# A change to a kernel

A Trainium2 kernel in raw Bass. Each change is traced through the code before it is run; then its result is given, and at the end why.

## The inputs

From the reference program:

~~~python
kernel_name = 'mk_prb_d1_jaxref_r8_4b669b'
~~~

The reference program's inputs, by name, type and shape:

~~~text
L0_attn_x: float32 [16, 512, 128]
L0_attn_W_qkv: float32 [128, 3072]
L0_attn_b_qkv: float32 [3072]
L0_attn_W_out: float32 [1024, 128]
L0_attn_b_out: float32 [128]
L0_ffn_wqkv: float32 [2, 128, 1536]
L0_ffn_q_scale: float32 [2, 64]
L0_ffn_k_scale: float32 [2, 64]
L0_ffn_wo: float32 [2, 512, 128]
L0_ffn_ln_g: float32 [2, 128]
L0_ffn_ln_b: float32 [2, 128]
L0_ffn_w1: float32 [2, 128, 682]
L0_ffn_b1: float32 [2, 682]
L0_ffn_w2: float32 [2, 341, 128]
L0_ffn_b2: float32 [2, 128]
~~~

## The kernel

This version passes the check below. Parts that the changes do not touch are left out, as marked.

~~~python
import itertools
import numpy as np
from contextlib import ExitStack
import concourse.bass as bass
from concourse import mybir
F32 = mybir.dt.float32
F32R = mybir.dt.float32r
BF16 = mybir.dt.bfloat16
ALU = mybir.AluOpType
ACT = mybir.ActivationFunctionType
AX = mybir.AxisListType
BATCH, SEQ, DIM = 16, 512, 128
P = 128
TILES = SEQ // P
HEAD = 64
HEADS = 16
PAIRS = HEADS * HEAD // P
WINDOW = 64
DEPTH = 2
LHEADS = 8
LPAIRS = LHEADS * HEAD // P
INNER = LHEADS * HEAD
HID = int(DIM * 4 * 2 / 3)
HID_CHUNKS = [(c, min(P, HID - c)) for c in range(0, HID, P)]
BAND = P + WINDOW
BLOCK = WINDOW
BLOCKS = SEQ // BLOCK
QK_SCALE = 8.0
EPS = 1e-5
MASK_ROW = 16000.0
MASK_CAUSAL = -5.0
MASK_BAND = -float(2.0 ** 110)
CAUSAL_AT = [0, 512, 1024, 896]
CAUSAL_USES = [(0, 512, [(0, 0)]), (512, 512, [(1, 0), (3, 384)]), (1024, 256, [(2, 0)])]
MAX_USES = [[(0, 0), (1, P)], [(2, 0)], [(3, 0)]]
A_ROUND = [("a_proj", 1), ("a_st", 0), ("a_ot", -1), ("a_max", 1), ("a_out", -1), ("a_pv", 0, 0),
           ("a_neg", 1), ("a_pv", 0, 1)]
F_ROUND = [("f_st", 0), ("f_max", 1), ("f_ot", -1), ("f_pv", 0, 0), ("f_neg", 1), ("f_pv", 0, 1)]
F_FRONT = [("f_q", 0), ("f_k", 0), ("f_v", 0), ("f_q", 1), ("f_qt", 0), ("f_k", 1), ("f_kt", 0), ("f_v", 1),
           ("f_q", 2), ("f_qt", 1), ("f_k", 2), ("f_kt", 1), ("f_v", 2), ("f_q", 3), ("f_qt", 2), ("f_k", 3), ("f_kt", 2),
           ("f_v", 3), ("f_qt", 3), ("f_kt", 3)]
RING = 8
def both(us):
    return [("pe", u, (), (2 * k, 2 * k + 1), ()) for k, u in enumerate(us)]
STEPS = {
    "norm": [("sp", 4.0, (), (), ()), ("dve", 2.0, (0,), (), ()), ("pool", 1.0, (1,), (), ()), ("dve", 1.4, (2,), (), ())],
    "xt": [("pe", 0.52, (), (0,), ()), ("act", 0.65, (0,), (), ()), ("dve", 0.75, (1,), (), (0,))],
    "a_proj": [("pe", 0.8, (), (0,), ()), ("pe", 0.74, (), (1,), ()), ("act", 0.72, (0,), (), (0,)), ("act", 0.72, (1,), (), (1,))],
    "a_v": [("pe", 0.86, (), (0,), ()), ("act", 0.62, (0,), (), (0,))],
    "a_max": both([0.22, 0.18, 0.24]) + [("dve", us, (b // 2,), (), (b,)) for b, us in enumerate((0.74, 0.74, 0.52, 0.52, 0.62, 0.62))],
    "a_neg": [("pe", 0.23, (), (0,), ()), ("act", 0.62, (0,), (), (0,))],
    "a_st": both([1.28, 1.28, 0.64]) + [("act", us, (b // 2,), (), (b,)) for b, us in enumerate((0.72, 0.6, 0.6, 0.6, 0.4, 0.4))],
    "a_pv": [("pe", 1.22, (), (0,), ()), ("dve", 0.65, (0,), (), (0,))],
    "a_ot": [("pe", 0.46, (), (0,), ()), ("act", 0.74, (0,), (), (0,))],
    "a_out": [("pe", 0.89, (), (0,), ()), ("dve", 0.74, (0,), (), (0,))],
    "f_first": [("pe", 0.52, (), (0,), ()), ("act", 1.25, (0,), (), (0,))],
    "f_q": [("pe", 0.89, (), (0,), ()), ("act", 0.62, (0,), (), ()), ("dve", 1.55, (1,), (), (0,)), ("dve", 0.7, (), (), ()),
            ("dve", 0.7, (), (), ()), ("pool", 2.45, (3,), (), ()), ("pool", 1.05, (4,), (), ())],
    "f_k": [("pe", 0.89, (), (0,), ()), ("act", 0.62, (0,), (), ()), ("dve", 1.55, (1,), (), (0,)), ("dve", 0.7, (), (), ()),
            ("pool", 2.3, (3,), (), ()), ("pool", 1.25, (2,), (), ()), ("pool", 1.05, (5,), (), ())],
    "f_v": [("pe", 0.87, (), (0,), ()), ("act", 1.8, (0,), (), (0,))],
    "f_qt": [("pe", 0.45, (), (0,), ()), ("act", 0.62, (0,), (), (0,))],
    "f_kt": [("pe", 0.45, (), (0,), ()), ("act", 0.62, (0,), (), (0,))],
    "f_max": both([0.2, 0.18]) + [("dve", 0.67, (b // 2,), (), (b,)) for b in range(4)],
    "f_neg": [("pe", 0.25, (), (0,), ()), ("act", 0.62, (0,), (), (0,))],
    "f_st": both([1.5]) + [("act", 0.62, (0,), (), (b,)) for b in range(2)],
    "f_pv": [("pe", 0.64, (), (0,), ()), ("dve", 0.65, (0,), (), (0,))],
    "f_ot": [("pe", 0.46, (), (0,), ()), ("act", 0.62, (0,), (), (0,))],
    "f_wo": [("pe", 3.45, (), (0,), ()), ("dve", 1.45, (0,), (), (0,))],
    "f_mean": [("pe", 0.87, (), (0,), ()), ("act", 1.25, (0,), (), (0,))],
    "f_var": [("pe", 0.9, (), (0,), ()), ("dve", 0.15, (0,), (), (0,)), ("pool", 0.95, (1,), (), ())],
    "f_rep": [("pe", 1.0, (), (0,), ()), ("dve", 0.8, (0,), (), (0,)), ("act", 0.75, (1,), (), ())],
    "f_gate": [("pe", 0.9, (), (k,), ()) for k in range(3)] + [("act", us, (k,), (), (k,)) for k, us in enumerate((2.0, 0.7, 0.6))],
    "f_up": [("pe", 0.9, (), (0,), ()), ("dve", 0.78, (0,), (), (0,))],
    "f_down": [("pe", 2.6, (), (0,), ()), ("dve", 1.55, (0,), (), (0,))],
    "out": [("pe", 1.82, (), (0,), ()), ("dve", 0.75, (0,), (), (0,))]}
TILING = {"a_max": "rows", "a_st": "rows", "f_max": "rows", "f_st": "rows", "a_pv": "columns", "f_pv": "columns"}
CHANGE = 0.09
HOP = {"pe": 0.15, "act": 0.1, "dve": 0.15, "pool": 0.2, "sp": 0.1}
def rounds(steps, pairs, layer=()):
    return [(step[0], *layer, r + step[1], *step[2:]) for r in range(-1, pairs + 1) for step in steps
            if 0 <= r + step[1] < pairs]
def attention_round(r):
    out = []
    for step in A_ROUND:
        task = (step[0], r + step[1], *step[2:])
        if 0 <= task[1] < PAIRS:
            out.append(task)
            if task[0] == "a_proj" and task[1] % 2 == 0:
                out.append(("a_v", task[1] // 2, 0))
            elif task[0] == "a_max" and task[1] % 2 == 0:
                out.append(("a_v", task[1] // 2, 1))
    return out
def layer_tasks(l):
    start = [("norm",), ("f_first",)] if l == 0 else []
    tail = [(kind, l) for kind in ("f_wo", "f_mean", "f_var", "f_rep", "f_gate")] + [("f_up", l, j) for j in range(len(HID_CHUNKS))]
    return start + [(kind, l, t) for kind, t in F_FRONT] + rounds(F_ROUND, LPAIRS, (l,)) + tail + [("f_down", l)] + \
        ([("out",)] if l == DEPTH - 1 else [])
ATTENTION = [("xt",)] + [task for r in range(-1, PAIRS + 1) for task in attention_round(r)]
A_FRONT = ("xt", "a_proj", "a_v", "a_max", "a_neg")
STREAMS = [layer_tasks(0), layer_tasks(1), [task for task in ATTENTION if task[0] in A_FRONT],
           [task for task in ATTENTION if task[0] not in A_FRONT]]
LAST_UP = len(HID_CHUNKS) - 1
def pair_before(i, kind, p, *rest):
    return [(i, (kind, p, *rest), 0) if p >= 0 else (i - 1, (kind, p + PAIRS, *rest), 0)]
# ... lines 106 to 123 left out
        first = [(i, ("f_first",) if at[0] == 0 else ("f_down", 0), 99)]
# ... lines 125 to 146 left out
def holds(kind, k):
    return {("f_q", 1): [("f_k", 3)], ("f_k", 1): [("f_q", 3)], ("f_q", 2): [("f_k", 5)], ("f_k", 2): [("f_q", 4)],
            ("f_q", 4): [("f_k", 6)], ("f_k", 5): [("f_q", 6)], ("f_q", 6): [("f_qt", 0)], ("f_k", 6): [("f_kt", 0)],
            ("a_st", 3): [("a_pv", 0)], ("f_st", 1): [("f_pv", 0)], ("a_ot", 1): [("a_out", 0)]}.get((kind, k), [])
LAST_OF = {kind: len(steps) - 1 for kind, steps in STEPS.items()}
CLAIMS = {kind: 1 + max((b for *_, claims, _ in steps for b in claims), default=-1) for kind, steps in STEPS.items()}
ON_PE = {kind: sum(us for engine, us, *_ in steps if engine == "pe") for kind, steps in STEPS.items()}
class Course:
    def __init__(self, idle, tiling, engines, slots, used, done, latest, at, before):
        self.tiling = tiling
        self.idle, self.engines, self.slots, self.used = idle, engines, slots, used
        self.done, self.latest, self.at, self.before = done, latest, at, before
# ... lines 159 to 167 left out
        for k, (engine, us, after, claims, freed) in enumerate(STEPS[task[0]]):
# ... lines 169 to 184 left out
    def after(self, i, task, at, idle, engines, ends, read):
        slots = list(self.slots)
        for slot, t in read:
            slots[slot] = t
        done = {**self.done, (i, task): ends}
        done.pop((i - 3, task), None)
        return Course(idle, TILING.get(task[0]) if ON_PE[task[0]] else self.tiling, engines, slots, self.used + CLAIMS[task[0]], done, {**self.latest, task[0]: ends}, at,
                      (self.before, (i, task)))
def least_idle(width, offsets, spread, weight):
    share = []
    for part in STREAMS:
# ... lines 196 to 226 left out
ORDER = least_idle(40, (0.0, 1.4, 1.1, 1.2), 0.2, 0.05)
PLACE = {event: k for k, event in enumerate(ORDER)}
assert len(PLACE) == len(ORDER) == BATCH * sum(len(part) for part in STREAMS)
def earlier(i, task, which):
    for k in range(PLACE[i, task] - 1, -1, -1):
        if which(ORDER[k][1]):
            return ORDER[k]
    return None, None
def before_it(i, task, other):
    return earlier(i, task, lambda t: t == other)[0]
def numbered(marks):
    return [(event, m) for event in ORDER for m in marks.get(event[1][0], ())]
class Signal:
    def __init__(self, sem, marks):
        self.sem = sem
        self.at = {name: k + 1 for k, name in enumerate(numbered(marks))}
    def now(self, i, task, mark):
        return self.at[(i, task), mark]
    def wait(self, engine, i, task, mark):
        if i is not None:
            engine.wait_ge(self.sem, self.now(i, task, mark))
class Ring:
    def __init__(self, banks, filled, read, marks):
        self.banks, self.filled, self.read = banks, filled, read
        n = len(banks)
        self.use = {name: (k % n, k // n + 1) for k, name in enumerate(numbered(marks))}
    def slot(self, i, task, mark):
        return self.use[(i, task), mark][0]
    def bank(self, i, task, mark):
        return self.banks[self.slot(i, task, mark)]
    def wait_filled(self, engine, i, task, mark):
        if i is not None:
            slot, n = self.use[(i, task), mark]
            engine.wait_ge(self.filled[slot], n)
    def wait_read(self, engine, i, task, mark):
        if i is not None:
            slot, n = self.use[(i, task), mark]
            engine.wait_ge(self.read[slot], n)
    def latest(self, i, task, uses):
        last = {}
        for other, mark in uses:
            j = before_it(i, task, other)
            slot, n = self.use[(j, other), mark]
            last[slot] = max(last.get(slot, 0), n)
        return last
    def wait_all_read(self, engine, i, task, uses):
        for slot, n in self.latest(i, task, uses).items():
            engine.wait_ge(self.read[slot], n)
    def claim(self, engine, i, task, mark, after=()):
        return self.claims(engine, i, task, [mark], after)[0]
    def claims(self, engine, i, task, marks, after=()):
        last = self.latest(i, task, after)
        for mark in marks:
            slot, n = self.use[(i, task), mark]
            last[slot] = max(last.get(slot, 0), n - 1)
        for slot, n in last.items():
            if n > 0:
                engine.wait_ge(self.read[slot], n)
        return [self.bank(i, task, mark) for mark in marks]
    def raise_filled(self, ins, i, task, mark):
        ins.then_inc(self.filled[self.slot(i, task, mark)], 1)
    def raise_read(self, ins, i, task, mark):
        ins.then_inc(self.read[self.slot(i, task, mark)], 1)
# ... lines 290 to 304 left out
def prenorm_attention_and_local_transformer(nc, x, W_qkv, b_qkv, W_out, b_out, wqkv, q_scale, k_scale,
                                            wo, ln_g, ln_b, w1, b1, w2, b2, rope, out):
    ctx = ExitStack()
    with ctx:
        def sb(name, shape, dt=F32):
            return ctx.enter_context(nc.sbuf_tensor(name, shape, dt))
        def sem(name):
            return ctx.enter_context(nc.semaphore(name))
        Wqkv = [sb(f"Wqkv_{s}", [P, 3 * HEADS * HEAD], F32R) for s in ("hi", "lo")]
        Wout = sb("Wout", [P, PAIRS, DIM])
        Lqkv = [sb(f"Lqkv{l}", [P, 3 * INNER]) for l in range(DEPTH)]
        Lwo = [sb(f"Lwo{l}", [P, LPAIRS, DIM]) for l in range(DEPTH)]
        Lw1 = [sb(f"Lw1{l}", [P, 2 * HID]) for l in range(DEPTH)]
        Lw2 = [sb(f"Lw2{l}", [P, len(HID_CHUNKS), DIM]) for l in range(DEPTH)]
        bqkv = sb("bqkv", [P, 3 * PAIRS])
        bout = sb("bout", [P, 1])
        lng, lnb = sb("lng", [P, DEPTH]), sb("lnb", [P, DEPTH])
        b1s = sb("b1s", [P, DEPTH, 2, len(HID_CHUNKS)])
        b2s = sb("b2s", [P, DEPTH])
        rope_t = sb("rope_t", [P, DEPTH, 4, TILES, HEAD])
        ident = sb("ident", [P, P])
        identb = sb("identb", [P, P], BF16)
        mask_row = sb("mask_row", [P, P], BF16)
        future_k = sb("future_k", [P, P], BF16)
        band = sb("band", [P, 2, BAND], BF16)
        row_of = sb("row_of", [P, 2, P], BF16)
        future = sb("future", [P, SEQ], BF16)
        later_k = sb("later_k", [P, P], BF16)
        ahead = sb("ahead", [P, SEQ], BF16)
        no_key = sb("no_key", [P, BLOCK], BF16)
        masked_last = sb("masked_last", [P, P], BF16)
        minus_first = sb("minus_first", [P, P], BF16)
        masked_first = sb("masked_first", [P, P], BF16)
        minus_half = sb("minus_half", [P, LHEADS])
        center = sb("center", [P, P])
        mean_of = sb("mean_of", [P, 2])
        x_res = sb("x_res", [P, TILES, DIM])
        x_rows = sb("x_rows", [P, TILES, DIM])
        xT = [sb(f"xT_{s}", [P, SEQ], F32R) for s in ("hi", "lo")]
        lT = sb("lT", [P, SEQ])
# ... lines 345 to 355 left out
        neg = [sb(f"neg{b}", [P, TILES, P], BF16) for b in range(2)]
        negT = [sb(f"negT{b}", [P, SEQ], BF16) for b in range(2)]
        probs = [sb(f"probs{b}", [P, 1280]) for b in range(2)]
        Oa = sb("Oa", [P, TILES, P])
        OaT = sb("OaT", [P, SEQ])
        rec_a = sb("rec_a", [P, TILES])
        aT = sb("aT", [P, SEQ])[:, :]
        aT_sum = sb("aT_sum", [P, SEQ])[:, :]
        Qf = [sb(f"Qf{l}", [P, LPAIRS, SEQ]) for l in range(DEPTH)]
        K_padded = [sb(f"Kf{l}", [P, BLOCK + LPAIRS * SEQ]) for l in range(DEPTH)]
        Kf = [part[:, BLOCK:].rearrange("p (c n) -> p c n", c=LPAIRS) for part in K_padded]
        Vf = [sb(f"Vf{l}", [P, TILES, LHEADS, HEAD + 1]) for l in range(DEPTH)]
        V_shifted = [sb(f"V_shifted{l}", [P, TILES, LHEADS, HEAD + 1]) for l in range(DEPTH)]
        negf = [sb(f"negf{b}", [P, TILES, P], BF16) for b in range(2)]
        negfT = [sb(f"negfT{b}", [P, SEQ], BF16) for b in range(2)]
        lprobs = [sb(f"lprobs{b}", [P, SEQ]) for b in range(2)]
        Of = sb("Of", [P, TILES, P])
        scales = Qf[1][:, 3, :].rearrange("p (l k d) -> p l k d", l=DEPTH, k=4)
        staging = [part[:, 0:3, :].rearrange("p c n -> p (c n)") for part in (Kf[1], Qf[1])]
        kn = sb("kn", [P, INNER])
        rec_f = sb("rec_f", [P, TILES])
        scratch = sb("scratch", [P, 4, SEQ])
        qn = sb("qn", [P, INNER])
        qkn = [qn[:, :], kn[:, :]]
        ss = [sb(f"ss{s}", [P, LHEADS]) for s in range(2)]
        ssc = sb("ssc", [P, LHEADS])
        rnorm = [sb(f"rnorm{s}", [P, LHEADS]) for s in range(2)]
        squares, turn_a, turn_b, turned = (scratch[:, k] for k in range(4))
        ff = sb("ff", [P, 3, SEQ])
        gate = [ff[:, j] for j in range(3)]
        squared, centred, scaled = (ff[:, j] for j in range(3))
        out_a = yT[:, :].rearrange("p (t d) -> p t d", t=TILES)
        OfT = Qf
        GLU = sb("GLU", [P, len(HID_CHUNKS), SEQ])
        below = GLU[:, 0, :].bitcast(BF16)[:, 0:SEQ]
        banks = [ctx.enter_context(nc.psum_tensor(f"bank{k}", [P, 512], F32)) for k in range(8)]
        psum = Ring(banks[0:RING], [sem(f"bank{k}_filled") for k in range(RING)],
                    [sem(f"bank{k}_read") for k in range(RING)], dict(
            a_proj="qk", a_v="v", a_neg="m", a_ot="o", a_out="u", f_first="h", f_q="q", f_k="k", f_v="v", f_qt="q", f_kt="k", f_neg="m", f_ot="o",
            f_wo="w", f_mean="c", f_var="v", f_rep="r", f_gate=(0, 1, 2), f_up="a", f_down="w", out="t", xt="x",
            a_max=[(u, j) for u in range(3) for j in range(2)], f_max=[(u, j) for u in range(2) for j in range(2)],
            a_st=[(u, j) for u in range(3) for j in range(2)], f_st=[(0, j) for j in range(2)],
            a_pv="v", f_pv="v"))
        xt_ready = Signal(sem("xt_ready"), dict(xt="x"))
        lt_ready = Signal(sem("lt_ready"), dict(f_rep="h"))
# ... lines 401 to 409 left out
        x_loaded, x_again, stored = (sem(name) for name in ("x_loaded", "x_again", "stored"))
        params, consts, tables, halved = (sem(name) for name in ("params", "consts", "tables", "halved"))
        whole = [sem(f"whole{k}") for k in range(2)]
        bias_in = sem("bias_in")
# ... lines 414 to 417 left out
        HALF = [slice(j * HEAD, (j + 1) * HEAD) for j in range(2)]
        heads = lambda ap: ap.rearrange("p (h d) -> p h d", d=HEAD)
        tiles_of = lambda ap: ap.rearrange("p (t n) -> p t n", t=TILES)
        block = ctx.enter_context(nc.Block())
        @block.sync
        def _(sp):
            count = 0
            def load(dst, row, done):
                sp.dma_start(dst, x[row].rearrange("a (t p) d -> p (a t) d", p=P)).then_inc(done, 16)
            def param(dst, src):
                nonlocal count
                sp.dma_start(dst, src, allow_slow_non_contiguous=True).then_inc(params, 16)
                count += 16
            def turn_tables(l):
                hh = HEAD // 2
                for kind in range(4):
                    sp.dma_start(rope_t[:, l, kind, :, :], rope[kind].rearrange("(t p) d -> p t d", p=P)).then_inc(rope_in[l], 16)
                for s, src in enumerate((q_scale, k_scale)):
                    for kind, at, n, frm in ((2 * s, 0, HEAD, 0), (2 * s + 1, 0, hh, hh), (2 * s + 1, hh, hh, 0)):
                        sp.dma_start(scales[:, l, kind, at:at + n],
                                     src[l:l + 1, frm:frm + n].broadcast_to([P, n])).then_inc(rope_in[l], 16)
            def weights(l):
                sp.dma_start(Lwo[l][:, :, :], wo[l].rearrange("(c p) n -> p c n", p=P)).then_inc(whole[l], 16)
                sp.dma_start(Lw1[l][:, :], w1[l]).then_inc(whole[l], 16)
                for j, (c, n) in enumerate(HID_CHUNKS):
                    sp.dma_start(Lw2[l][0:n, j, :], w2[l, c:c + n, :]).then_inc(whole[l], 16)
            load(x_res[:, :, :], slice(0, 1), x_loaded)
            sp.dma_start(Lqkv[0][:, :], wqkv[0]).then_inc(whole_qkv[0], 16)
            turn_tables(0)
            for k, part in enumerate(staging):
                sp.dma_start(part, W_qkv[:, k * PIECE:(k + 1) * PIECE]).then_inc(staged[k], 16)
            for j in range(PAIRS // 4):
                sp.dma_start(bqkv[:, 12 * j:12 * (j + 1)], b_qkv.rearrange("(c p) -> p c", p=P)[:, 12 * j:12 * (j + 1)],
                             allow_slow_non_contiguous=True).then_inc(bias_in, 16)
            sp.wait_ge(consts, CONSTS)
            for part in range(2):
                rows = slice(part * HEAD, (part + 1) * HEAD)
                for k in range(2):
                    of = slice(k * HEAD, (k + 1) * HEAD)
                    sp.dma_start(row_of[rows, k, :], mask_row[of, :]).then_inc(halved, 16)
                sp.dma_start(later_k[rows, :], future_k[HEAD:P, :]).then_inc(halved, 16)
                sp.dma_start(ahead[rows, :], below[0:BLOCK, :]).then_inc(halved, 16)
            for part in negf:
                sp.dma_start(part[BLOCK:P, :, :], part[0:BLOCK, :, :]).then_inc(halved, 16)
            weights(0)
            sp.dma_start(Wout[:, :, :], W_out.rearrange("(c p) n -> p c n", p=P)).then_inc(whole[0], 16)
            param(bout[:, :], b_out.rearrange("(p a) -> p a", a=1))
            param(lng[:, :], ln_g.rearrange("l p -> p l"))
            param(lnb[:, :], ln_b.rearrange("l p -> p l"))
            param(b2s[:, :], b2.rearrange("l p -> p l"))
            for l in range(DEPTH):
                for half in range(2):
                    for j, (c, m) in enumerate(HID_CHUNKS):
                        at = half * HID + c
                        param(b1s[0:m, l, half, j:j + 1], b1[l, at:at + m].rearrange("(p a) -> p a", a=1))
            assert count == PARAMS, count
            sp.dma_start(Lqkv[1][:, :], wqkv[1]).then_inc(whole_qkv[1], 16)
            turn_tables(1)
            weights(1)
            sp.sem_inc(stored, 16)
            psum.wait_filled(sp, 0, ("xt",), "x")
            load(x_res[:, :, :], slice(1, 2), x_loaded)
            for i in range(BATCH):
                psum.wait_read(sp, i - 1 if i else None, ("out",), "t")
                load(x_rows[:, :, :], slice(i, i + 1), x_again)
                if i + 2 < BATCH:
                    psum.wait_filled(sp, i + 1, ("xt",), "x")
                    load(x_res[:, :, :], slice(i + 2, i + 3), x_loaded)
                psum.wait_read(sp, i, ("out",), "t")
                sp.dma_start(out[slice(i, i + 1)].rearrange("a (t p) d -> p (a t) d", p=P), out_a).then_inc(stored, 16)
            sp.wait_ge(stored, 16 * BATCH + 16)
        @block.gpsimd
        def _(pool):
            g = nc.gpsimd
            made = [0]
            def const(ins):
                made[0] += 1
                ins.then_inc(consts, 1)
                pool.wait_ge(consts, made[0])
            def select(m, compare, fill, base, pattern, by_row):
                const(g.affine_select(out=m, in_=m, compare_op=compare, fill=fill, base=base, pattern=pattern,
                                      channel_multiplier=by_row))
            def make_early():
                const(g.memset(ident[:, :], 0.0))
                select(ident[:, :], ALU.not_equal, 1.0, 0, [[-1, P]], 1)
                const(g.memset(minus_half[:, :], -0.5))
                for r in resid:
                    const(g.memset(r[:, :], 0.0))
                assert made[0] == EARLY
            def make_rest():
                const(g.tensor_copy(identb[:, :], ident[:, :]))
                const(g.memset(mask_row[:, :], 0.0))
                select(mask_row[:, :], ALU.not_equal, MASK_ROW, 0, [[-1, P]], 1)
                const(g.memset(future[:, :], 0.0))
                select(future[:, SEQ - P:SEQ], ALU.is_ge, MASK_ROW * MASK_CAUSAL, 0, [[-1, P]], 1)
                const(g.memset(future_k[:, :], 0.0))
                select(future_k[:, :], ALU.is_ge, MASK_CAUSAL, 0, [[1, P]], -1)
                const(g.memset(band[:, :, :], 0.0))
                const(g.memset(band[:, 0, 0:WINDOW], MASK_BAND))
                select(band[:, :, :], ALU.is_ge, MASK_BAND, 0, [[0, 2], [1, BAND]], -1)
                select(band[:, :, :], ALU.is_ge, MASK_BAND, WINDOW, [[0, 2], [-1, BAND]], 1)
                const(g.memset(below, 0.0))
                select(below.rearrange("p (b n) -> p b n", n=BLOCK), ALU.is_ge, MASK_BAND, 0, [[0, BLOCKS], [1, BLOCK]], -1)
                const(g.memset(no_key[:, :], MASK_BAND))
                const(g.memset(masked_last[:, :], 0.0))
                for part in HALF:
                    select(masked_last[:, 0:HEAD], ALU.not_equal, MASK_ROW, -part.start, [[-1, HEAD]], 1)
                    select(masked_last[:, :], ALU.not_equal, -1.0, 1 - part.stop, [[0, P]], 1)
                for part in K_padded:
                    const(g.memset(part[:, 0:BLOCK], 0.0))
                for part in V_shifted:
                    const(g.memset(part[:, 0, :, :], 0.0))
                    const(g.memset(part[:, :, :, HEAD:HEAD + 1], 1.0))
                const(g.memset(minus_first[:, :], 0.0))
                const(g.memset(masked_first[:, :], 0.0))
                select(masked_first[:, 0:HEAD], ALU.not_equal, MASK_ROW, 0, [[-1, HEAD]], 1)
                select(masked_first[:, 0:HEAD], ALU.not_equal, MASK_ROW, -HEAD, [[-1, HEAD]], 1)
                for part in HALF:
                    for rows in (minus_first, masked_first):
                        const(g.memset(rows[part.start:part.start + 1, :], -1.0))
                for b in range(2):
                    const(g.memset(Va[b][:, :, :, HEAD:HEAD + 1], 1.0))
                for part in Vf:
                    const(g.memset(part[:, :, :, HEAD:HEAD + 1], 1.0))
                const(g.memset(center[:, :], -1.0 / DIM))
                select(center[:, :], ALU.not_equal, 1.0 - 1.0 / DIM, 0, [[-1, P]], 1)
                const(g.memset(mean_of[:, :], 1.0 / DIM))
                for b in range(2):
                    const(g.memset(neg[b][:, :, :], 0.0))
                    select(neg[b][:, :, :].rearrange("p t (j r) -> p (t j) r", j=2), ALU.is_ge, MASK_CAUSAL, 0, [[0, 2 * TILES], [-1, HEAD]], 1)
                    const(g.memset(negf[b][:, :, :], 0.0))
                    select(negf[b][:, :, :].rearrange("p t (j r) -> p (t j) r", j=2), ALU.is_ge, MASK_BAND, 0, [[0, 2 * TILES], [1, HEAD]], -1)
                assert made[0] == CONSTS, made[0]
            make_early()
            for i, task in ORDER:
                kind = task[0]
                if (i, task) == (0, ("f_first",)):
                    make_rest()
                if kind == "norm":
                    norm_ready.wait(pool, i, task, "e")
                    g.tensor_tensor(rstd[:, :], var_eps[:, :], minus_half[:, 0:TILES], ALU.pow).then_inc(rstd_ready.sem, 1)
# ... lines 559 to 581 left out
        def _(act):
            a = nc.scalar
            def alone(i, task, mark, dst, src, func=ACT.Copy, **kw):
                psum.wait_filled(act, i, task, mark)
                psum.raise_read(a.activation(dst, src, func, **kw), i, task, mark)
            for i, task in ORDER:
                kind = task[0]
                if kind == "xt":
                    if i == 0:
                        for k in range(WPIECES):
                            act.wait_ge(staged[k // 3], 16)
                            a.activation(Wqkv[0][:, k * SEQ:(k + 1) * SEQ], staging[k // 3][:, k % 3 * SEQ:(k % 3 + 1) * SEQ],
                                         ACT.Copy).then_inc(split_hi, 1)
                        act.wait_ge(bias_in, 16 * (PAIRS // 4))
                    other = ("a_proj", PAIRS - 1)
# ... lines 597 to 599 left out
                    psum.wait_filled(act, i, task, "x")
                    a.activation(xT[0][:, :], psum.bank(i, task, "x")[:, :], ACT.Copy).then_inc(xt_ready.sem, 1)
                elif kind == "a_proj":
                    p = task[1]
# ... lines 604 to 644 left out
                elif kind == "f_first":
# ... lines 646 to 648 left out
                    psum.wait_filled(act, i, task, "h")
                    a.activation(resid[0][HALF[0], 0:SEQ], psum.bank(i, task, "h")[HALF[0], :], ACT.Copy)
                    psum.raise_read(a.activation(resid[0][HALF[1], 1:SEQ + 1], psum.bank(i, task, "h")[HALF[1], :], ACT.Copy), i,
                                    task, "h")
                elif kind in ("f_q", "f_k"):
                    c = kind[2]
                    j0, t0 = earlier(i, task, lambda t: t[0] in ("f_q", "f_k"))
                    sums_ready.wait(act, j0, t0, j0 is not None and t0[0][2])
                    psum.wait_filled(act, i, task, c)
                    a.activation(squares, psum.bank(i, task, c)[:, :], ACT.Square).then_inc(squares_ready.sem, 1)
                elif kind == "f_v":
                    j0, t0 = earlier(i, task, lambda t: t == ("f_pv", task[1], LPAIRS - 1, 1))
                    psum.wait_filled(act, j0, t0, "v")
                    psum.wait_filled(act, i, task, "v")
                    _, l, t = task
                    bank = heads(psum.bank(i, task, "v"))
                    a.activation(V_shifted[l][HALF[1], t, :, 0:HEAD], bank[HALF[0]], ACT.Copy)
                    if t + 1 < TILES:
                        a.activation(V_shifted[l][HALF[0], t + 1, :, 0:HEAD], bank[HALF[1]], ACT.Copy)
                    psum.raise_read(a.activation(Vf[l][:, t, :, 0:HEAD], bank, ACT.Copy), i, task, "v")
                elif kind in ("f_qt", "f_kt"):
                    _, l, t = task
                    c = kind[2]
                    if i == 0 and l == 1 and t == 0:
                        act.wait_ge(split_lo, WPIECES)
                        act.wait_ge(tables, 4 * DEPTH)
                    j0, t0 = earlier(i, task, lambda t: t == ("f_wo", l))
                    psum.wait_filled(act, j0, t0, "w")
                    alone(i, task, c, (Qf if c == "q" else Kf)[l][:, :, t * P:(t + 1) * P],
                          psum.bank(i, task, c)[:, :].rearrange("p (c n) -> p c n", n=P))
                elif kind == "f_ot":
                    alone(i, task, "o", OfT[task[1]][:, task[2], :], psum.bank(i, task, "o")[:, :])
                elif kind == "f_mean":
                    j0, t0 = earlier(i, task, lambda t: t[0] == "f_up" and t[2] == LAST_UP)
                    psum.wait_read(act, j0, t0, "a")
                    psum.wait_filled(act, i, task, "c")
                    a.activation(centred, psum.bank(i, task, "c")[:, :], ACT.Copy)
                    psum.raise_read(a.activation(squared, psum.bank(i, task, "c")[:, :], ACT.Square), i, task, "c")
                elif kind == "f_rep":
# ... lines 688 to 702 left out
        def _(dve):
            v = nc.vector
            def turned_tables(l):
                dve.wait_ge(rope_in[l], 16 * 10)
                for kind in range(4):
                    v.tensor_tensor(rope_t[:, l, kind], rope_t[:, l, kind],
                                    scales[:, l, kind:kind + 1, :].broadcast_to([P, TILES, HEAD]), ALU.mult).then_inc(tables, 1)
                dve.wait_ge(tables, 4 * (l + 1))
# ... lines 711 to 726 left out
            for i, task in ORDER:
# ... lines 728 to 732 left out
                elif kind == "xt":
                    if i == 0:
# ... lines 735 to 739 left out
                        dve.wait_ge(split_lo, WPIECES)
                        dve.wait_ge(consts, CONSTS)
                    xt_ready.wait(dve, i, task, "x")
                    psum.raise_read(v.tensor_tensor(xT[1][:, :], psum.bank(i, task, "x")[:, :], xT[0][:, :].bitcast(F32),
# ... lines 744 to 757 left out
                elif kind == "f_max":
                    p = task[2]
                    if i == 0 and task == ("f_max", 0, 0):
                        dve.wait_ge(halved, HALVED)
                    j0, t0 = earlier(i, task, lambda t: t[0] == "f_neg" and t[2] % 2 == p % 2)
                    psum.wait_filled(dve, j0, t0, "m")
# ... lines 764 to 797 left out
                    def table(term, a, b):
                        return rope_t[:, l, 2 * s + term, t, a:b].unsqueeze(1).broadcast_to([P, LHEADS, b - a])
# ... lines 800 to 879 left out
        def _(pe):
            mm = nc.tensor.matmul
            pe.wait_ge(consts, EARLY)
            def product(dst, left, right):
                mm(dst, left[0], right[0], start=True, stop=False)
                mm(dst, left[1], right[0], start=False, stop=False)
                return mm(dst, left[0], right[1], start=False, stop=True)
            def transposes(i, task, mark, src, after=()):
                bank = psum.claim(pe, i, task, mark, after)
                for t in range(TILES):
                    ins = nc.tensor.transpose(bank[:, t * P:(t + 1) * P], src(t), ident[:, :])
                psum.raise_filled(ins, i, task, mark)
            def tile(t):
                return slice(t * P, (t + 1) * P)
            def leading(ap):
                return ap.bitcast(BF16).rearrange("p (n two) -> p n two", two=2)[:, :, 1]
            for i, task in ORDER:
# ... lines 897 to 918 left out
                elif kind == "a_max":
                    p = task[1]
                    psum.wait_all_read(pe, i, task, [(("a_proj", p), m) for m in "qk"])
                    Q, K = leading(Qa[p % 2][:, :]), leading(Ka[p % 2][:, :])
# ... lines 923 to 949 left out
                elif kind in ("a_neg", "f_neg"):
                    if i == 0 and task in (("a_neg", 0), ("f_neg", 0, 0)):
                        pe.wait_ge(consts, CONSTS)
                    src, other, u = (neg, "a_max", 2) if kind == "a_neg" else (negf, "f_max", 1)
                    bank = psum.claim(pe, i, task, "m", [((other, *task[1:]), (k, 1)) for k in range(u + 1)])[:, :].bitcast(BF16)
# ... lines 955 to 957 left out
                elif kind == "a_st":
                    p = task[1]
                    if p == 0 and i == 0:
                        pe.wait_ge(halved, HALVED)
                    after = [(("a_proj", p), "q"), (("a_proj", p), "k"), (("a_neg", p), "m")]
                    for u, (_, _, uses) in enumerate(CAUSAL_USES):
                        bank = psum.claims(pe, i, task, [(u, j) for j in range(2)], after if u == 0 else [])
                        for k, at in uses:
                            end = at + SEQ - k * P
                            queries = slice(k * P, SEQ)
                            for j in range(2):
                                mm(bank[j][:, at:end], Ka[p % 2][HALF[j], tile(k)], Qa[p % 2][HALF[j], queries],
                                   start=True, stop=False)
                            if k < TILES - 1:
                                for j in range(2):
                                    mm(bank[j][:, at + P:end], minus_first[HALF[j], :], negT[p % 2][HALF[j], (k + 1) * P:SEQ],
                                       start=False, stop=False)
                            for j in range(2):
                                mm(bank[j][:, at:at + P], masked_first[HALF[j], :], negT[p % 2][HALF[j], tile(k)],
                                   start=False, stop=False)
                            last = [mm(bank[j][:, at:at + P], row_of[HALF[j], 1, :], later_k[HALF[j], :],
                                       start=False, stop=True) for j in range(2)]
                        for j in range(2):
                            psum.raise_filled(last[j], i, task, (u, j))
                elif kind == "f_st":
                    _, l, p = task
                    if i == 0 and task == ("f_st", 0, 0):
                        pe.wait_ge(halved, HALVED)
                    after = [(("f_neg", l, p), "m")]
                    if p == 0:
                        after += [((f"f_{m}t", l, t), m) for t in range(TILES) for m in "qk"]
                    bank = psum.claims(pe, i, task, [(0, j) for j in range(2)], after)
                    for j in range(2):
                        mm(bank[j][:, :], row_of[HALF[j], 1, :], ahead[HALF[j], :], start=True, stop=False)
                    for j in range(2):
                        mm(bank[j][:, 0:BLOCK], row_of[HALF[j], 0, :], no_key[HALF[j], :], start=False, stop=False)
                    for b in range(BLOCKS):
                        keys = slice(p * SEQ + b * BLOCK, p * SEQ + (b + 2) * BLOCK)
                        queries = slice(b * BLOCK, (b + 1) * BLOCK)
                        for j in range(2):
                            mm(bank[j][:, queries], K_padded[l][HALF[j], keys], Qf[l][HALF[j], p, queries],
                               start=False, stop=False)
                    last = [mm(bank[j][:, :], masked_last[HALF[j], :], negfT[p % 2][HALF[j], :], start=False, stop=True)
                            for j in range(2)]
                    for j in range(2):
                        psum.raise_filled(last[j], i, task, (0, j))
                elif kind == "a_pv":
                    p, j = task[1], task[2]
                    bank = psum.claim(pe, i, task, "v", [(("a_v", p // 2, half), "v") for half in range(2)] +
                                      [(("a_st", p), (u, j)) for u in range(3)])
                    for t in range(TILES):
                        for k in range(t + 1):
                            at = CAUSAL_AT[k] + (t - k) * P
                            for part in HALF:
                                ins = mm(bank[part, t * (HEAD + 1):(t + 1) * (HEAD + 1)],
                                         probs[j][:, at + part.start:at + part.stop],
                                         Va[p // 2 % 2][:, k, 2 * (p % 2) + j, :], start=(k == 0), stop=(k == t))
                    psum.raise_filled(ins, i, task, "v")
                elif kind == "f_pv":
                    _, l, p, j = task
                    after = [(("f_st", l, p), (0, j))]
                    if p == 0 and j == 0:
                        after += [(("f_v", l, t), "v") for t in range(TILES)]
                    bank = psum.claim(pe, i, task, "v", after)
                    for b in range(BLOCKS):
                        t = b // 2
                        V = (Vf if b % 2 else V_shifted)[l]
                        ins = mm(bank[HALF[b % 2], t * (HEAD + 1):(t + 1) * (HEAD + 1)], lprobs[j][:, b * BLOCK:(b + 1) * BLOCK],
                                 V[:, t, 2 * p + j, :], start=True, stop=True)
                    psum.raise_filled(ins, i, task, "v")
                elif kind == "a_ot":
                    transposes(i, task, "o", lambda t: Oa[:, t, :], [(("a_pv", task[1], 1), "v")])
                elif kind == "f_ot":
                    transposes(i, task, "o", lambda t: Of[:, t, :], [(("f_pv", task[1], task[2], 1), "v")])
                elif kind == "a_out":
                    p = task[1]
# ... lines 1034 to 1036 left out
                    bank = psum.claim(pe, i, task, "u")
                    psum.raise_filled(mm(bank[:, :], Wout[:, p, :], OaT[:, :], start=True, stop=True), i, task, "u")
                elif kind == "f_first":
                    norm_ready.wait(pe, i, ("norm",), "n")
# ... lines 1041 to 1079 left out
                elif kind == "f_rep":
                    rstd_ready.wait(pe, i, ("f_var", task[1]), "p")
                    bank = psum.claim(pe, i, task, "r")
                    for t in range(TILES):
                        ins = mm(bank[:, tile(t)], lrstd[:, t:t + 1].broadcast_to([P, P]), ident[:, :], start=True, stop=True)
                    psum.raise_filled(ins, i, task, "r")
                elif kind == "f_gate":
                    l = task[1]
                    lt_ready.wait(pe, i, ("f_rep", l), "h")
                    for j, (c, m) in enumerate(HID_CHUNKS):
                        bank = psum.claim(pe, i, task, j)
                        psum.raise_filled(mm(bank[0:m, :], Lw1[l][:, HID + c:HID + c + m], lT[:, :], start=True, stop=True), i, task, j)
                elif kind == "f_up":
                    _, l, j = task
                    c, m = HID_CHUNKS[j]
                    bank = psum.claim(pe, i, task, "a")
                    psum.raise_filled(mm(bank[0:m, :], Lw1[l][:, c:c + m], lT[:, :], start=True, stop=True), i, task, "a")
                elif kind == "f_down":
                    l = task[1]
                    bank = psum.claim(pe, i, task, "w", [(("f_up", l, LAST_UP), "a")])
                    for j, (c, m) in enumerate(HID_CHUNKS):
                        ins = mm(bank[:, :], Lw2[l][0:m, j, :], GLU[0:m, j, :], start=(j == 0), stop=(j == LAST_UP))
                    psum.raise_filled(ins, i, task, "w")
                elif kind == "out":
                    other = ("a_out", PAIRS - 1)
                    psum.wait_read(pe, before_it(i, task, other), other, "u")
                    bank = psum.claim(pe, i, task, "t", [(("f_down", DEPTH - 1), "w")])
                    for t in range(TILES):
                        mm(bank[:, tile(t)], aT[:, tile(t)], ident[:, :], start=True, stop=False)
                        ins = mm(bank[:, tile(t)], yT[:, tile(t)], ident[:, :], start=False, stop=True)
                    psum.raise_filled(ins, i, task, "t")
PARAMS = 16 * (4 + DEPTH * 2 * len(HID_CHUNKS))
CONSTS = 54
HALVED = 16 * 10
WPIECES = 3 * HEADS * HEAD // SEQ
PIECE = 3 * HEADS * HEAD // 2
EARLY = 3 + 3
WHOLE = [16 * (3 - l + len(HID_CHUNKS)) for l in range(DEPTH)]
_INS = ["L0_attn_x", "L0_attn_W_qkv", "L0_attn_b_qkv", "L0_attn_W_out", "L0_attn_b_out", "L0_ffn_wqkv",
        "L0_ffn_q_scale", "L0_ffn_k_scale", "L0_ffn_wo", "L0_ffn_ln_g", "L0_ffn_ln_b", "L0_ffn_w1", "L0_ffn_b1",
        "L0_ffn_w2", "L0_ffn_b2"]
def kernel(**inputs):
# ... lines 1122 to 1124 left out
    from concourse.bass_utils import run_bass_kernel_spmd as _run
    nc = _bacc.Bacc("TRN2", target_bir_lowering=False, num_devices=1, dynamic_dma_scratch_size=1024)
    arrays, args = {}, []
    for name in _INS:
        a = _np.ascontiguousarray(inputs[name])
        arrays[f"in_{name}"] = a
        args.append(nc.dram_tensor(f"in_{name}", a.shape, _mybir.dt.from_np(a.dtype), kind="ExternalInput").ap())
    rope = rope_tables()
    arrays["in_rope"] = rope
    args.append(nc.dram_tensor("in_rope", rope.shape, _mybir.dt.float32, kind="ExternalInput").ap())
    out = nc.dram_tensor("out_0", (BATCH, SEQ, DIM), _mybir.dt.float32, kind="ExternalOutput").ap()
# ... lines 1136 to 1139 left out
~~~

## The check

Each version is built for the chip and then run in the instruction-level simulator with its race detector on. The run must end, and the outputs must be finite and agree with the reference within bounds. A version can fail by a data race, a semaphore race, a deadlock, NaN or inf, wrong values, a read of memory that it has not written, or a refusal by the build. The simulator fills memory that was never written with NaN and refuses most reads of bytes that still belong to an earlier tile.

## Change 1, to the kernel above

~~~diff
--- before.py
+++ after.py
@@ -63,7 +63,7 @@
     "f_kt": [("pe", 0.45, (), (0,), ()), ("act", 0.62, (0,), (), (0,))],
     "f_max": both([0.2, 0.18]) + [("dve", 0.67, (b // 2,), (), (b,)) for b in range(4)],
     "f_neg": [("pe", 0.25, (), (0,), ()), ("act", 0.62, (0,), (), (0,))],
-    "f_st": both([1.5]) + [("act", 0.62, (0,), (), (b,)) for b in range(2)],
+    "f_st": both([1.55]) + [("act", 0.62, (0,), (), (b,)) for b in range(2)],
     "f_pv": [("pe", 0.64, (), (0,), ()), ("dve", 0.65, (0,), (), (0,))],
     "f_ot": [("pe", 0.46, (), (0,), ()), ("act", 0.62, (0,), (), (0,))],
     "f_wo": [("pe", 3.45, (), (0,), ()), ("dve", 1.45, (0,), (), (0,))],
@@ -332,7 +332,7 @@
         later_k = sb("later_k", [P, P], BF16)
         ahead = sb("ahead", [P, SEQ], BF16)
         no_key = sb("no_key", [P, BLOCK], BF16)
-        masked_last = sb("masked_last", [P, P], BF16)
+        masked = [sb(f"masked_{s}", [P, P], BF16) for s in ("even", "odd")]
         minus_first = sb("minus_first", [P, P], BF16)
         masked_first = sb("masked_first", [P, P], BF16)
         minus_half = sb("minus_half", [P, LHEADS])
@@ -362,10 +362,9 @@
         aT = sb("aT", [P, SEQ])[:, :]
         aT_sum = sb("aT_sum", [P, SEQ])[:, :]
         Qf = [sb(f"Qf{l}", [P, LPAIRS, SEQ]) for l in range(DEPTH)]
-        K_padded = [sb(f"Kf{l}", [P, BLOCK + LPAIRS * SEQ]) for l in range(DEPTH)]
-        Kf = [part[:, BLOCK:].rearrange("p (c n) -> p c n", c=LPAIRS) for part in K_padded]
+        Kf = [sb(f"Kf{l}", [P, LPAIRS, SEQ]) for l in range(DEPTH)]
         Vf = [sb(f"Vf{l}", [P, TILES, LHEADS, HEAD + 1]) for l in range(DEPTH)]
-        V_shifted = [sb(f"V_shifted{l}", [P, TILES, LHEADS, HEAD + 1]) for l in range(DEPTH)]
+        V_crossed = [sb(f"V_crossed{l}", [P, TILES, LHEADS, HEAD + 1]) for l in range(DEPTH)]
         negf = [sb(f"negf{b}", [P, TILES, P], BF16) for b in range(2)]
         negfT = [sb(f"negfT{b}", [P, SEQ], BF16) for b in range(2)]
         lprobs = [sb(f"lprobs{b}", [P, SEQ]) for b in range(2)]
@@ -388,6 +387,7 @@
         OfT = Qf
         GLU = sb("GLU", [P, len(HID_CHUNKS), SEQ])
         below = GLU[:, 0, :].bitcast(BF16)[:, 0:SEQ]
+        of_odd = GLU[:, 1, :].bitcast(BF16)[:, 0:SEQ]
         banks = [ctx.enter_context(nc.psum_tensor(f"bank{k}", [P, 512], F32)) for k in range(8)]
         psum = Ring(banks[0:RING], [sem(f"bank{k}_filled") for k in range(RING)],
                     [sem(f"bank{k}_read") for k in range(RING)], dict(
@@ -458,7 +458,7 @@
                 sp.dma_start(later_k[rows, :], future_k[HEAD:P, :]).then_inc(halved, 16)
                 sp.dma_start(ahead[rows, :], below[0:BLOCK, :]).then_inc(halved, 16)
             for part in negf:
-                sp.dma_start(part[BLOCK:P, :, :], part[0:BLOCK, :, :]).then_inc(halved, 16)
+                sp.dma_start(part[BLOCK:P, :, :], tiles_of(of_odd)[0:BLOCK, :, :]).then_inc(halved, 16)
             weights(0)
             sp.dma_start(Wout[:, :, :], W_out.rearrange("(c p) n -> p c n", p=P)).then_inc(whole[0], 16)
             param(bout[:, :], b_out.rearrange("(p a) -> p a", a=1))
@@ -517,15 +517,18 @@
                 select(band[:, :, :], ALU.is_ge, MASK_BAND, 0, [[0, 2], [1, BAND]], -1)
                 select(band[:, :, :], ALU.is_ge, MASK_BAND, WINDOW, [[0, 2], [-1, BAND]], 1)
                 const(g.memset(below, 0.0))
-                select(below.rearrange("p (b n) -> p b n", n=BLOCK), ALU.is_ge, MASK_BAND, 0, [[0, BLOCKS], [1, BLOCK]], -1)
+                by_block = below.rearrange("p (t two n) -> p t two n", two=2, n=BLOCK)
+                select(by_block[:, :, 0, :], ALU.is_ge, MASK_BAND, 0, [[0, TILES], [-1, BLOCK]], 1)
+                select(by_block[:, :, 1, :], ALU.is_ge, MASK_BAND, 0, [[0, TILES], [1, BLOCK]], -1)
+                const(g.memset(of_odd, 0.0))
+                select(of_odd.rearrange("p (t r) -> p t r", r=HEAD), ALU.is_ge, MASK_BAND, 0, [[0, 2 * TILES], [1, HEAD]], -1)
                 const(g.memset(no_key[:, :], MASK_BAND))
-                const(g.memset(masked_last[:, :], 0.0))
-                for part in HALF:
-                    select(masked_last[:, 0:HEAD], ALU.not_equal, MASK_ROW, -part.start, [[-1, HEAD]], 1)
-                    select(masked_last[:, :], ALU.not_equal, -1.0, 1 - part.stop, [[0, P]], 1)
-                for part in K_padded:
-                    const(g.memset(part[:, 0:BLOCK], 0.0))
-                for part in V_shifted:
+                for first, rows in zip((1, 0), masked):
+                    const(g.memset(rows[:, :], 0.0))
+                    for part in HALF:
+                        select(rows[:, 0:HEAD], ALU.not_equal, MASK_ROW, first - part.start, [[-1, HEAD]], 1)
+                        select(rows[:, :], ALU.not_equal, -1.0, 1 - part.stop, [[0, P]], 1)
+                for part in V_crossed:
                     const(g.memset(part[:, 0, :, :], 0.0))
                     const(g.memset(part[:, :, :, HEAD:HEAD + 1], 1.0))
                 const(g.memset(minus_first[:, :], 0.0))
@@ -546,7 +549,7 @@
                     const(g.memset(neg[b][:, :, :], 0.0))
                     select(neg[b][:, :, :].rearrange("p t (j r) -> p (t j) r", j=2), ALU.is_ge, MASK_CAUSAL, 0, [[0, 2 * TILES], [-1, HEAD]], 1)
                     const(g.memset(negf[b][:, :, :], 0.0))
-                    select(negf[b][:, :, :].rearrange("p t (j r) -> p (t j) r", j=2), ALU.is_ge, MASK_BAND, 0, [[0, 2 * TILES], [1, HEAD]], -1)
+                    select(negf[b][:, :, :].rearrange("p t (j r) -> p (t j) r", j=2), ALU.is_ge, MASK_BAND, -1, [[0, 2 * TILES], [-1, HEAD]], 1)
                 assert made[0] == CONSTS, made[0]
             make_early()
             for i, task in ORDER:
@@ -662,9 +665,9 @@
                     psum.wait_filled(act, i, task, "v")
                     _, l, t = task
                     bank = heads(psum.bank(i, task, "v"))
-                    a.activation(V_shifted[l][HALF[1], t, :, 0:HEAD], bank[HALF[0]], ACT.Copy)
+                    a.activation(V_crossed[l][HALF[0], t, :, 0:HEAD], bank[HALF[0]], ACT.Copy)
                     if t + 1 < TILES:
-                        a.activation(V_shifted[l][HALF[0], t + 1, :, 0:HEAD], bank[HALF[1]], ACT.Copy)
+                        a.activation(V_crossed[l][HALF[1], t + 1, :, 0:HEAD], bank[HALF[1]], ACT.Copy)
                     psum.raise_read(a.activation(Vf[l][:, t, :, 0:HEAD], bank, ACT.Copy), i, task, "v")
                 elif kind in ("f_qt", "f_kt"):
                     _, l, t = task
@@ -990,15 +993,17 @@
                     for j in range(2):
                         mm(bank[j][:, :], row_of[HALF[j], 1, :], ahead[HALF[j], :], start=True, stop=False)
                     for j in range(2):
-                        mm(bank[j][:, 0:BLOCK], row_of[HALF[j], 0, :], no_key[HALF[j], :], start=False, stop=False)
+                        mm(bank[j][:, 0:BLOCK], row_of[HALF[j], 1, :], no_key[HALF[j], :], start=False, stop=False)
                     for b in range(BLOCKS):
-                        keys = slice(p * SEQ + b * BLOCK, p * SEQ + (b + 2) * BLOCK)
-                        queries = slice(b * BLOCK, (b + 1) * BLOCK)
+                        keys = slice(b * BLOCK, (b + 1) * BLOCK)
+                        queries = slice(b * BLOCK, min((b + 2) * BLOCK, SEQ))
                         for j in range(2):
-                            mm(bank[j][:, queries], K_padded[l][HALF[j], keys], Qf[l][HALF[j], p, queries],
+                            mm(bank[j][HALF[b % 2], queries], Kf[l][HALF[j], p, keys], Qf[l][HALF[j], p, queries],
                                start=False, stop=False)
-                    last = [mm(bank[j][:, :], masked_last[HALF[j], :], negfT[p % 2][HALF[j], :], start=False, stop=True)
-                            for j in range(2)]
+                    blocks_of = lambda ap: ap.rearrange("p (t two n) -> p t two n", two=2, n=BLOCK)
+                    for odd in range(2):
+                        last = [mm(blocks_of(bank[j][:, :])[:, :, odd, :], masked[odd][HALF[j], :],
+                                   blocks_of(negfT[p % 2][HALF[j], :])[:, :, odd, :], start=False, stop=(odd == 1)) for j in range(2)]
                     for j in range(2):
                         psum.raise_filled(last[j], i, task, (0, j))
                 elif kind == "a_pv":
@@ -1021,7 +1026,7 @@
                     bank = psum.claim(pe, i, task, "v", after)
                     for b in range(BLOCKS):
                         t = b // 2
-                        V = (Vf if b % 2 else V_shifted)[l]
+                        V = (Vf if b % 2 else V_crossed)[l]
                         ins = mm(bank[HALF[b % 2], t * (HEAD + 1):(t + 1) * (HEAD + 1)], lprobs[j][:, b * BLOCK:(b + 1) * BLOCK],
                                  V[:, t, 2 * p + j, :], start=True, stop=True)
                     psum.raise_filled(ins, i, task, "v")
@@ -1109,7 +1114,7 @@
                         ins = mm(bank[:, tile(t)], yT[:, tile(t)], ident[:, :], start=False, stop=True)
                     psum.raise_filled(ins, i, task, "t")
 PARAMS = 16 * (4 + DEPTH * 2 * len(HID_CHUNKS))
-CONSTS = 54
+CONSTS = 60
 HALVED = 16 * 10
 WPIECES = 3 * HEADS * HEAD // SEQ
 PIECE = 3 * HEADS * HEAD // 2
~~~

### Trace

1. The hunks, in order.
 - `STEPS["f_st"]`: PE time 1.5 to 1.55, which alters the planned order.
 - `masked_last` becomes two tiles, `masked[0]` (even) and `masked[1]` (odd).
 - `K_padded` goes and `Kf` becomes a plain tile. `V_shifted` becomes `V_crossed`.
 - New view `of_odd` in `GLU[:, 1, :]`.
 - DMA source for `negf[64:128]` becomes `of_odd`.
 - Pool: `below` gets two selects, `of_odd` a memset and a select, `masked` two memsets and eight selects, and the `K_padded` memsets go.
 - `negf` select: base -1, reversed slopes.
 - `f_v`: destinations in `V_crossed`.
 - `f_st`: `no_key` on upper partitions, products per key block, and a split final mask.
 - `f_pv` reads `V_crossed`. `CONSTS` 54 to 60.

2. Does `CONSTS` agree? `below` goes from 2 constants to 3 (+1). `of_odd` adds 2. `masked_last` took 1+4=5, and `masked` takes 2×5=10 (+5). The two `K_padded` memsets go (-2). The net is +6, so 60 holds. `HALVED` is 2×(2+1+1)+2=10 DMAs, unchanged.

3. Order and the `f_st` time. Waits are computed from `ORDER`, so a new order renumbers the signals consistently. `least_idle` is partly left out, so the order itself cannot be formed.

4. Is `of_odd` written before it is read? `const` waits for each increment on Pool, and `sp.wait_ge(consts, CONSTS)` stands before the copies. `HID`=341 gives three chunks, so `GLU[:, 1, :]` exists, with 512 fp32 viewed as 1024 bf16 and cut to 512. `tiles_of(of_odd)[0:64]` is [64,4,128], matching `part[64:128]`. The copy counts in `halved`. The first `f_max` waits on `HALVED` in DVE, and the later `f_up`/GLU work lies behind it through `f_st` and `f_pv`. This closes.

5. Layout of the new scores. Key block b goes to `bank[j][HALF[b % 2], queries]` with queries in blocks b and b+1; the last, b=7, covers 448:512. Even query blocks thus have their own keys on partitions 0..63 and the previous block's on 64..127; odd blocks have previous on 0..63 and own on 64..127. `V_crossed[HALF[0], t]` takes block 2t and `V_crossed[HALF[1], t+1]` takes block 2t+1, which fits even b=2t. `Vf` fits odd b. For b=0 the upper half has no keys: `row_of[.,1,:]` is rows 64..127 of the diagonal, so `no_key` masks partitions 64..127, and `V_crossed[:,0]` was zeroed there. The scores there are start=True values plus masks, finite (about -2^124 each, two together under 2^128).

6. Legality of these products. Each j has its own bank, so row tiles never share a bank. The `start=True` product covers all 512 columns and 128 partitions, which by the Trainium skill's PSUM page clears the bits of the whole bank and sets them by its own write, so later ones add. Only the odd columns end with stop=True; `a_st` also leaves columns `at + P:end` without a stopping write, and the skill says the last flag has no effect.

7. Upper-half masks. Even blocks: `by_block[:, :, 0]` keeps p - n >= 0, so previous key p >= query n is kept, the window. Odd: keeps n - p >= 0, causal. `ahead` takes rows 0..63 and maps them to outputs 64..127. Correct.

8. Lower-half masks, query side. `negf` has queries on partitions and (head, r) on columns. For rows 0..63 the new select keeps p - r - 1 >= 0, so r >= p is masked; intended key is r+1, and r+1 > p is causal. Rows 64..127 from `of_odd` keep r >= p, the window with key r. In both, r=63 is the spare row, which `masked` multiplies by -1: it carries the query's maximum. The DVE line storing it is left out, but the -1 row, whose product subtracts a per-query value, requires it.

9. Contents of `masked`, run by hand. A select fills where base + p - c = 0.
 - Odd (`first`=0): part 0 base 0 fills p=c, 0..63; then base -63 fills row 63 with -1. Part 1 base -64 fills p=64+c; then row 127 gets -1. Correct.
 - Even (`first`=1): part 0 base 1 fills p=c-1, rows 0..62 to columns 1..63. Row 63 becomes -1 in all 128 columns. Part 1 base 1-64=-63 fills p=c+63: c=1..63 gives rows 64..126, as wanted, but c=0 gives p=63.

10. Does anything restore element [63, 0]? The part 1 select runs over `rows[:, 0:HEAD]`, all 128 partitions, after part 0's row select. The last select has base 1-128=-127 and touches only p=127. So `masked[0][63, 0]` ends as `MASK_ROW`=16000 rather than -1. No later line writes `masked`.

11. The effect. For head j=0, `masked[0][HALF[0], :]` is the left operand, rows 0..63. On every even query block, output partition 0 receives 16000 × negfT[63, q] in place of -negfT[63, q]. Partition 0 is the first key of the query's own block, which is never causally masked. With a maximum m of about 1, its score becomes about 16000, and the exponential in ACT overflows fp32 to inf. The probability multiplies V and the ones column, giving inf in numerator and denominator; the division then gives inf × 0, a NaN. For a negative m the score drops to a large negative value; query 0 has that key alone, so its sum would be 0 and its reciprocal inf. Over cosine scores scaled by 8, with up to 128 keys, positive maxima are to be expected for most queries.

12. Remaining places. `staging` uses `Kf[1][:, 0:3, :]`, contiguous as before, and no Pool memset now touches that tile. Activation copies in `f_v` now keep their partitions. `Kf` is fully written by `f_kt` before `f_st` through the `after` list. No race shows here.

13. Weighing: ordering, counts and shapes close. The shifted diagonal leaking into row 63 is certain on every schedule, and it drives an exponential far out of range at the first local attention. The forecast is a non-finite value, above merely wrong finite values.

Verdict before the run: it produces NaN or inf (chance of passing: 4 in 100).

### Result

The version produced NaN or inf.

~~~text
NonfiniteError: dt.float32@bank1_set:[[512, 128], [1, 512]]_acted has 256 nonfinite elements, 0.390625%
~~~

## Trying a fix

Steps 9 to 11 found this fault. In bank1's 128 × 512 activated scores, 256 nonfinite elements are 0.390625%: one partition over four even query blocks of 64. That fits output partition 0, fed by `masked[0][63, 0]` = `MASK_ROW` instead of -1.

~~~diff
--- before.py
+++ after.py
@@ -528,4 +528,5 @@
                     for part in HALF:
                         select(rows[:, 0:HEAD], ALU.not_equal, MASK_ROW, first - part.start, [[-1, HEAD]], 1)
+                    for part in HALF:
                         select(rows[:, :], ALU.not_equal, -1.0, 1 - part.stop, [[0, P]], 1)
                 for part in V_crossed:
~~~

Both diagonals are now filled before either -1 row, so the row select overwrites element [63, 0] with -1; row 127 is treated likewise. The shifted diagonals keep rows 0..62 and 64..126. Each tile still takes one memset and four selects, so `CONSTS` stays 60. The odd tile is unchanged in value. The remaining risk is a hidden fault in the crossed layout or in the planned order, but masks and value rows match when recounted. Chance of passing: 91 in 100.

The patched version passed the check.

The pass confirms that restoring the -1 on element [63, 0] closes the fault, and that the rest of the change meets the check in the simulator; the patched version was not run on a chip. The patch cures the fault and gives up nothing: each tile keeps its memset and four selects, and no wait is added. The printed code shows no other place to mend.

## Why change 1 failed

The deciding rule comes from the code: a later select overwrites an earlier one wherever its equation holds. Before the change, part 1 of `masked_last` had base `-part.start` = -64, so its diagonal began at row 64 and never reached row 63. A chip would compute from the same wrong constant, so it would be harmed too.

The trace in hindsight. Steps 9 and 10 decided it, and they hold. One false step: step 11 says "up to 128 keys", but the window leaves each query at most 65, since for the query at place q of its block 64 - q keys of the previous block and q + 1 of its own survive the masks. Steps 8 and 11 rested on left-out lines for what row 63 holds and for the exponential; the result supports both, and fits the positive case in all 256 columns. Step 3 left the order open; the patched version settles that the order it plans meets the check.

To carry over. When a constant tile is built by successive selects and a diagonal is shifted, work out each later select's cells, the end columns included, and check that it overwrites no earlier value that must stay.
